# A change to a kernel

A Trainium2 kernel in raw Bass. Each change is traced through the code before it is run; then its result is given, and at the end why.

## The inputs

From the reference program:

~~~python
kernel_name = 'mk_macaron_d2_jaxref_r8_782ae7'
~~~

The reference program's inputs, by name, type and shape:

~~~text
L0_attn_hidden_states: float32 [1, 1024, 256]
L0_attn_Wq: float32 [256, 256]
L0_attn_Wk: float32 [256, 256]
L0_attn_Wv: float32 [256, 256]
L0_attn_Wo: float32 [256, 256]
L0_attn_learnable_bias: float32 [32, 128]
L0_attn_softmax_offset: float32 [32]
L0_ffn_gate_cp: float32 [2033]
L0_ffn_up_cp: float32 [2033]
L0_ffn_down_cp: float32 [2033]
L1_attn_w_q: float32 [256, 2048]
L1_attn_w_kv: float32 [256, 1024]
L1_attn_w_dense: float32 [2048, 256]
L1_ffn_w_gate_up: float32 [2048, 256]
L1_ffn_w_proj: float32 [256, 1024]
~~~

## The kernel

This version passes the check below. Parts that the changes do not touch are left out, as marked.

~~~python
from contextlib import ExitStack
import numpy as np
import concourse.bass as bass
from concourse import mybir
F32 = mybir.dt.float32
F32R = mybir.dt.float32r
BF16 = mybir.dt.bfloat16
F16 = mybir.dt.float16
U8 = mybir.dt.uint8
U32 = mybir.dt.uint32
ALU = mybir.AluOpType
ACT = mybir.ActivationFunctionType
AX_X = mybir.AxisListType.X
P = 128
S = 1024
D = 256
TB = S // P
KT = D // P
HALF = 512
INTER = 1024
MT = INTER // P
LN_EPS = 1e-5
RMS_EPS = float(np.finfo(np.float32).eps)
BIG = float(2.0 ** 100)
LOWEST = -3.0e38
H0 = 32
D0 = D // H0
BAND = 128
GH = 4
NG = H0 // GH
ROWS = 96
H1 = 16
GR = 4
DH = 128
SCALE1 = DH ** -0.5
QG = 64
QMIN = 1e-8
NCTRL = max(16, int(INTER * D / 128.9))
NW = INTER * D
NCHUNK = NW // P
SEG_ROWS = 32
def spline_grid():
    t = np.linspace(0.0, NCTRL - 1.0, NW, dtype=np.float64)
    i = np.clip(np.floor(t).astype(np.int64), 0, NCTRL - 2)
    first = i[::P]
    f0 = t[::P] - first
    in_next = i.reshape(NCHUNK, P) > first[:, None]
    assert (i.reshape(NCHUNK, P) - first[:, None]).max() == 1
    return first, f0, in_next
def round12(a):
    b = np.asarray(a, np.float32).view(np.uint32).astype(np.uint64)
    return ((b + 0x7FF + ((b >> 12) & 1)) & 0xFFFFF000).astype(np.uint32).view(np.float32)
def shape_constants():
# ... lines 54 to 63 left out
    gtab = np.tile(g.reshape(SEG_ROWS, NCHUNK), (3, 1)).astype(np.float32)
# ... lines 65 to 90 left out
def control_rows():
    first, _, _ = spline_grid()
    row = np.arange(SEG_ROWS)
    k = row // 16 + row % 4 - 1
    return np.clip(first[None, :] + k[:, None], 0, NCTRL - 1)
def element_bytes(dt):
    return {F32: 4, F32R: 4, BF16: 2, F16: 2, U32: 4}[dt]
def build(nc, a):
    ctx = ExitStack()
    with ctx:
        def sem(name):
            return ctx.enter_context(nc.semaphore(name))
        class Zone:
            def __init__(self, at):
                self.at = at
            def __call__(self, name, shape, dt):
                n = 1
                for d in shape[1:]:
                    n *= d
                t = nc.alloc_sbuf_tensor_at(name, shape, dt, offset=self.at)
                self.at += -(-n * element_bytes(dt) // 32) * 32
                return t
        with ExitStack() as named:
            bank = [named.enter_context(nc.psum_tensor(f"bank{i}", [P, HALF], F32))[:, :] for i in range(8)]
        pair = [ctx.enter_context(nc.psum_tensor(f"pair{i}", [P, 2 * HALF], F32)) for i in range(2)]
        keep = Zone(16512)
        X = keep("X", [P, TB, D], F32)
# ... lines 118 to 147 left out
        NHR = 3
# ... lines 149 to 154 left out
        OT = z("OT", [P, KT, S], F32)
        zone_q = z.at
        QN = 1024
        QC = QN // QG
# ... lines 159 to 186 left out
        QKP = z("QKP", [P, TB, 2, H0, 24], BF16)
        V9 = z("V9", [P, TB, H0, D0], F32)
        V32 = z("V32", [P, 2, TB, GH, 32], F32)
        QX = z("QX", [P, TB, GH, ROWS], BF16)
        KX = z("KX", [P, TB, GH, ROWS], BF16)
# ... lines 192 to 197 left out
        MX = z("MX", [P, 2, TB, GH, 3], F32)
        mt = [z(f"mt{i}", [P, TB, GH], F32) for i in range(4)]
        EO = z("EO", [P, 2, TB, GH], F32)
        DEN = z("DEN", [P, TB, GH], F32)
        REC = z("REC", [P, TB, GH], F32)
        offb = z("offb", [P, H0], F32)
        WOA = z("WOA", [P, 2, KT, D], F32R)
        zone_pt = z.at
        PT = z("PT", [P, 2, GH, S], F32)
# ... lines 207 to 209 left out
        WA = z("WA", [P, 2, KT, 3 * D], F32R)
# ... lines 211 to 223 left out
        C1 = z("C1", [P, 2, DH], F32)
        CT1 = z("CT1", [P, 2, S], F32R)
        mx1 = z("mx1", [P, 2], F32)
        nm1 = z("nm1", [P, 2], F32)
# ... lines 228 to 235 left out
        for name in ("x_in w_in cst_in cst pool_cst off_in sp_cp sp_gc sp_gt sp_mask sp_a sp_b sp_wf sp_pred "
# ... lines 237 to 242 left out
                     "k_mm k_hi k_lo v_mm1 v_hi v_lo qp qp_hi qp_lo sc sc_mx sc_nm sc_exp "
                     "tp tp_hi tp_lo pv1 rec_ c1 ct ct_hi ct_lo dn dn_acc fin fin_tr out").split():
            s[name] = sem(name)
        w0_in = [sem(f"w0_in{i}") for i in range(3)]
# ... lines 247 to 251 left out
        TR_OF_SUB = [0, 1, 3, 4, 5, 6]
        SUB_OF_FFN = [0, 2, 3, 5]
# ... lines 254 to 262 left out
        def tiles2(jb):
            return [(b, max(b * HALF, jb * P), (b + 1) * HALF - max(b * HALF, jb * P)) for b in range(2) if jb * P < (b + 1) * HALF]
        first2 = [sum(GH * len(tiles2(j)) for j in range(jb)) for jb in range(TB + 1)]
        N2 = first2[TB]
        SLOTS = TB * GH
        NBAND = GH * TB + GH
        LOOK1_SLOTS = 25
        LOOK1_BEFORE = 6
        BEFORE = [("k", 1, 0), ("q", 1, 0), ("o", -1, 0)]
        TURNS = {0: ("o", -1, 1), 2: ("k", 1, 1), 3: ("q", 1, 1),
                 7: ("k", 1, 2), 9: ("q", 1, 2), 13: ("k", 1, 3), 15: ("q", 1, 3), 27: ("m", 1, 0)}
        EXPAND_SLOT = 19
        def turn(g, slot):
            kind, d, h = TURNS.get(slot, (None, -NG, 0))
            return (kind, g + d, h) if 0 <= g + d < NG else None
        def turns_before(g):
            return [(kind, g + d, h) for kind, d, h in BEFORE if 0 <= g + d < NG]
        def look1_tiles(slot):
            if slot >= LOOK1_SLOTS:
                return []
            n, b = GH * N1 - LOOK1_BEFORE, LOOK1_BEFORE
            ks = range(b) if slot < 0 else range(b + n * slot // LOOK1_SLOTS, b + n * (slot + 1) // LOOK1_SLOTS)
            return [(k // N1, k % N1) for k in ks]
        def band_of(i0, ni, jb):
            return min(2 * P - (i0 - jb * P), ni), i0 - jb * P
        def count_band(g, jb, h, c):
            n = NBAND * g
            for j in range(jb + 1):
                per_head = sum(1 for _, i0, ni in tiles2(j) if band_of(i0, ni, j)[0] > 0)
                n += per_head * (GH if j < jb else h)
            return n + sum(1 for _, i0, ni in tiles2(jb)[:c + 1] if band_of(i0, ni, jb)[0] > 0)
        QX_OPS = 3 + 5
        TQ = []
# ... lines 296 to 299 left out
            TQ += turns_before(g) + [turn(g, slot) for slot in range(SLOTS) if turn(g, slot)]
        TQ += [("o", NG - 1, 0), ("o", NG - 1, 1)]
        at_tq = {u: i for i, u in enumerate(TQ)}
        def count_tq(use):
            return sum(1 for u in TQ[:at_tq[use] + 1] if u[0] != "o")
        def wait_tq_bank(eng, use):
            i = at_tq[use]
            if i:
                kind, g, h = TQ[i - 1]
                if kind == "o":
                    eng.wait_ge(s["on"], 2 * g + h + 1)
                else:
                    eng.wait_ge(s["tq_ev"], count_tq(TQ[i - 1]))
        STEPS = H1 * TB
        RT = []
        DENSE_AT = 5
        for n in range(STEPS + 1):
            if n >= TB and n % TB == DENSE_AT:
                RT += [("d", n // TB - 1, c) for c in range(4)]
            if n >= 1:
                RT += [("t", n - 1, c) for c in range(1 if (n - 1) % TB < 4 else 2)]
        RT += [("d", H1 - 1, c) for c in range(4)]
        at_rt = {u: i for i, u in enumerate(RT)}
        def count_rt(use):
            return sum(1 for u in RT[:at_rt[use] + 1] if u[0] == use[0])
        def wait_rt_bank(eng, use):
            i = at_rt[use] - 2
            if i >= 0:
                eng.wait_ge(s["tp_lo"] if RT[i][0] == "t" else s["dn_acc"], count_rt(RT[i]))
        block = ctx.enter_context(nc.Block())
        @block.sync
# ... lines 331 to 353 left out
            def strip_first(v):
                if v >= 2:
                    sp.wait_ge(s["s1_max"], N1 * (v - 1))
                sp.dma_start(stripS[:, v % 2, :], a["band_rows"][v]).then_inc(strip_s[v % 2], 16)
            def strips_second(g):
                if g >= 2:
                    sp.wait_ge(s["s2_band"], NBAND * (g - 1))
                sp.dma_start(stripT[:, g % 2, :, :], a["band_cols"][GH * g:GH * (g + 1)].rearrange("h p c -> p h c")).then_inc(strip_t[g % 2], 16)
            def maxima_rows(g):
                sp.wait_ge(s["tq_ev"], count_tq(("m", g, 0)))
                if g == 0:
                    sp.wait_ge(s["pool_cst"], 10)
                if g >= 2:
                    sp.wait_ge(s["q_zero"], GH * (g - 1))
                for h in range(GH):
                    sp.dma_start(QT2[ROWS:ROWS + 3, g % 2, h, :], MT3[3 * h:3 * h + 3, :]).then_inc(s["m_in"], 16)
# ... lines 370 to 405 left out
        def _(pool):
# ... lines 407 to 409 left out
            def norm(n):
                for h in range(2):
                    pool.wait_ge(s["ln_veps"], 2 * n + h + 1)
                    pool.tensor_tensor(rstd[:, 4 * h:4 * h + 4], veps[:, 4 * h:4 * h + 4], mhalf[:, 4 * h:4 * h + 4], ALU.pow).then_inc(s["ln_rstd"], 1)
            def squares(g):
                for t in range(2 * MT):
                    pool.wait_ge(s["sq"], 2 * MT * g + t + 1)
                    cols = sqa[:, HALF * (t // MT):HALF * (t // MT + 1)]
                    if t % MT == 0:
                        pool.tensor_scalar(cols, sq[:, t % 2, :], 1.0, 0.0, ALU.mult, ALU.add).then_inc(s["sqa"], 1)
                    else:
                        pool.wait_ge(s["sqa"], 2 * MT * g + t)
                        pool.tensor_tensor(cols, cols, sq[:, t % 2, :], ALU.add).then_inc(s["sqa"], 1)
                pool.wait_ge(s["rms_v"], g + 1)
                pool.tensor_tensor(rms_r[:, :], rms_v[:, :], mhalf[:, :], ALU.pow).then_inc(s["rms_r"], 1)
# ... lines 425 to 458 left out
        def _(act):
            def copy(out, in_):
                return act.activation(out, in_, ACT.Copy)
            def splines():
                for j in range(13):
                    if j < 12:
                        act.wait_ge(s["sp_a"], j + 1)
                        if j >= 2:
                            act.wait_ge(s["sp_lo"], j - 1)
                        copy(wf[:, j % 2, :], bank[4 + j % 2]).then_inc(s["sp_wf"], 1)
                    if j >= 1:
                        m, c = (j - 1) // 4, (j - 1) % 4
                        act.wait_ge(s["sp_pred"], j)
                        copy(W0[:, m, 0, HALF * c:HALF * (c + 1)], wf[:, (j - 1) % 2, :]).then_inc(s["sp_hi"], 1)
            def transposed(i):
                for b in range(4):
                    act.wait_ge(s["ln_tr"], 4 * i + b + 1)
                    copy(lnH[:, b % 2, HALF * (b // 2):HALF * (b // 2 + 1)], bank[b]).then_inc(s["ln_hi"], 1)
            def ffn(f, side=None):
                base, g = 2 * MT * f, f - 2
                def finish(tc):
                    act.wait_ge(s["down"], base + MT * (tc + 1))
                    for hh in range(2):
                        copy(OT[:, hh, HALF * tc:HALF * (tc + 1)], bank[2 * tc + hh]).then_inc(s["ot"], 1)
                for t in range(2 * MT + 1):
                    if t < 2 * MT:
                        act.wait_ge(s["gate"], base + t + 1)
                        if base + t >= 2:
                            act.wait_ge(s["h"], base + t - 1)
                        act.activation(sil[:, t % 2, :], bank[4 + t % 2], ACT.Silu).then_inc(s["silu"], 1)
                    if t >= 1:
                        u = t - 1
                        act.wait_ge(s["h"], base + u + 1)
                        if base + u >= NHR:
                            act.wait_ge(s["down"], base + u - NHR + 1)
                        copy(hH[:, (base + u) % NHR, :], hf[:, u % 2, :]).then_inc(s["hhi"], 1)
                        if g >= 0:
                            if 2 * MT * g + u >= 2:
                                act.wait_ge(s["sqa"], 2 * MT * g + u - 1)
                            act.activation(sq[:, u % 2, :], hf[:, u % 2, :], ACT.Square).then_inc(s["sq"], 1)
                    if t == MT + 2:
                        finish(0)
                    if side:
                        side(t)
                finish(1)
            def attention_weights():
                act.wait_ge(s["x_new"], TB)
                act.wait_ge(s["wa_in"], 16)
                copy(WA[:, 0, :, :], wa_raw[:, :, 0:3 * D]).then_inc(s["wa_hi"], 1)
                copy(WOA[:, 0, :, :], wa_raw[:, :, 3 * D:4 * D]).then_inc(s["wa_hi"], 1)
            def qkv():
                for tb in range(TB):
                    act.wait_ge(s["v_mm"], tb + 1)
                    copy(V9[:, tb, :, :].rearrange("p h d -> p (h d)"), bank[2 + tb % 2][:, 0:D]).then_inc(s["v9"], 1)
                    act.wait_ge(s["rt2"], tb + 1)
                    copy(QKP[:, tb, :, :, 0:D0], t1[:, tb % 2, :, :, :]).then_inc(s["p_hi"], 1)
                    act.wait_ge(s["p_r1"], tb + 1)
                    copy(QKP[:, tb, :, :, D0:2 * D0], t2[:, tb % 2, :, :, :]).then_inc(s["p_mid"], 1)
            tqb = bank[5].bitcast(BF16)
            def empty_tq(use):
                kind, g, h = use
                act.wait_ge(s["tq"], count_tq(use))
                if kind == "m":
                    if g:
                        act.wait_ge(s["m_in"], 16 * GH * g)
                    copy(MT3[:, :], tqb[0:3 * GH, :]).then_inc(s["tq_ev"], 1)
                else:
                    copy((KT2 if kind == "k" else QT2)[0:ROWS, g % 2, h, :], tqb[0:ROWS, :]).then_inc(s["tq_ev"], 1)
            def maxima(g):
                act.wait_ge(s["m_ops"], 8 * (g + 1))
                act.activation(EO[:, g % 2, :, :], mt[3][:, :, :], ACT.Exp).then_inc(s["eo"], 1)
                empty_tq(("m", g, 0))
            def attention():
# ... lines 532 to 535 left out
                for g in range(NG):
# ... lines 537 to 541 left out
                    for slot in range(SLOTS):
# ... lines 543 to 554 left out
                        use = turn(g, slot)
                        if use and use[0] == "m":
                            maxima(g + 1)
                        elif use and use[0] != "o":
                            empty_tq(use)
                outputs(NG - 1)
            def outputs(g):
                act.wait_ge(s["pv"], TB * (g + 1))
                if g:
                    act.wait_ge(s["otr"], 2 * g)
                for b in range(2):
                    copy(oS[:, HALF * b:HALF * (b + 1)], bank[6 + b]).then_inc(s["acc_ev"], 1)
            def quant_abs(c):
                act.wait_ge(s["q_ops"], 9 * c + 1)
                act.activation(q_abs[:, :], q_w[:, :], ACT.Abs).then_inc(s["q_abs_"], 1)
            def quant_out(c):
                act.wait_ge(s["q_tr"], c + 1)
                src = bank[4 + c % 2].bitcast(BF16)
                if c < 4:
                    copy(WGU1[:, :, 4 * P * c:4 * P * (c + 1)], src.rearrange("p (k n) -> p k n", k=2)).then_inc(s["q_ev"], 1)
                else:
                    copy(WD1[:, :, P * (c - 4):P * (c - 3)], src.rearrange("p (k n) -> p k n", k=8)).then_inc(s["q_ev"], 1)
            def grouped():
                for t in range(16):
                    act.wait_ge(s["k_mm"], t + 1)
                    dst = KH1[:, 0, t // 2, HALF * (t % 2):HALF * (t % 2 + 1)] if t < 8 else VH1[:, 0, t - 8, :]
                    copy(dst, bank[t % 4]).then_inc(s["k_hi"], 1)
                def scores(n):
                    ib = n % TB
                    act.wait_ge(s["sc_nm"], n + 1)
                    if n >= 2:
                        act.wait_ge(s["tp"], count_rt(("t", n - 2, 0 if (n - 2) % TB < 4 else 1)))
                        act.wait_ge(s["rec_"], n - 1)
                    m = 9 * (n // TB) + 1 + ib
                    act.activation(P1[:, n % 2, 0:P * (ib + 1)], pair[m % 2][:, 0:P * (ib + 1)], ACT.Exp,
                                   bias=nm1[:, n % 2:n % 2 + 1], scale=SCALE1, accum_out=den1[:, n % 2:n % 2 + 1]).then_inc(s["sc_exp"], 1)
                for n in range(-1, STEPS + 5):
                    if 2 <= n <= STEPS + 1:
                        m = n - 2
                        for c in range(1 if m % TB < 4 else 2):
                            use = ("t", m, c)
                            act.wait_ge(s["tp"], count_rt(use))
                            if m >= 3:
                                act.wait_ge(s["pv1"], m - 2)
                            nb = min(4, m % TB + 1 - 4 * c)
                            copy(PT1[:, m % 3, 0, HALF * c:HALF * c + P * nb], bank[4 + at_rt[use] % 2][:, 0:P * nb]).then_inc(s["tp_hi"], 1)
                    if 0 <= n < STEPS:
                        scores(n)
                    if n + 1 < STEPS and (n + 1) % TB == 0:
                        h = (n + 1) // TB
                        for c in range(2):
                            act.wait_ge(s["qp"], 2 * h + c + 1)
                            copy(QH1[:, 0, HALF * c:HALF * (c + 1)], pair[9 * h % 2][:, HALF * c:HALF * (c + 1)]).then_inc(s["qp_hi"], 1)
                    if n >= 5 and (n - 5) % 4 == 3:
                        q = (n - 5) // 4
                        act.wait_ge(s["ct"], n - 4)
                        if q >= 2:
                            act.wait_ge(s["dn"], 4 * (q // 2))
                        copy(CT1[:, 0, HALF * (q % 2):HALF * (q % 2 + 1)], bank[7]).then_inc(s["ct_hi"], 1)
            splines()
            transposed(0)
            ffn(0)
            transposed(1)
            attention_weights()
            qkv()
            attention()
            transposed(2)
            transposed(3)
            ffn(1, side=lambda t: quant_abs((t - 1) // 2) if t % 2 == 1 and t < 12 else None)
            for c in range(6):
                quant_out(c)
            transposed(4)
            ffn(2)
            transposed(5)
# ... lines 629 to 632 left out
        def _(pe):
            def products(out, lhs, rhs, passes, last_kt=KT, first=True, last=True):
                todo = [(k, l, r) for k in range(last_kt) for l, r in passes]
                for i, (k, l, r) in enumerate(todo):
                    ins = pe.matmul(out, lhs(l, k), rhs(r, k), start=first and i == 0, stop=last and i == len(todo) - 1)
                return ins
            def ln(part, k, lo, n):
                return (lnH if part == 0 else lnL)[:, k, lo:lo + n]
            def splines():
                pe.wait_ge(s["cst"], 3)
                for j in range(12):
                    m, c = j // 4, j % 4
                    if c == 0:
                        pe.wait_ge(s["sp_gc"], 3 * (m + 1))
                    view = gcR[:, m % 2, :].rearrange("p (i k) -> p k i", k=KT if m < 2 else MT)
                    rhs = view[:, c // 2, HALF * (c % 2):HALF * (c % 2 + 1)] if m < 2 else view[:, 2 * c:2 * c + 2, :]
                    if j >= 2:
                        pe.wait_ge(s["sp_wf"], j - 1)
                    pe.matmul(bank[4 + j % 2], btabR[:, 0:P], rhs, start=True, stop=True).then_inc(s["sp_a"], 1)
                    if j >= 2:
                        pe.wait_ge(s["sp_pred"], j - 1)
                    pe.matmul(bank[6 + j % 2], btabR[:, P:2 * P], rhs, start=True, stop=True).then_inc(s["sp_b"], 1)
            def transposed(i, ready, per_half):
                for th in range(2):
                    pe.wait_ge(ready, per_half[th])
                    for hh in range(2):
                        for b in range(4):
                            ins = pe.transpose(bank[2 * th + hh][:, P * b:P * (b + 1)], xn[:, 4 * th + b, P * hh:P * (hh + 1)], ident)
                        ins.then_inc(s["ln_tr"], 1)
            def norm(n):
                i = TR_OF_SUB[n]
                transposed(i, s["ln_xn"], (TB * n + 4, TB * n + 8))
            def ffn(f):
                n = SUB_OF_FFN[f]
                base, g = 2 * MT * f, f - 2
                passes = PASSES3 if f < 2 else PASSES2
                def gate_up(t):
                    tc, mt_ = t // MT, t % MT
                    for m, (b, name, freed) in enumerate(((4, "gate", "silu"), (6, "up", "h"))):
                        if base + t >= 2:
                            pe.wait_ge(s[freed], base + t - 1)
                        if f < 2:
                            def lhs(p, k):
                                return W0[:, m, p, INTER * k + P * mt_:INTER * k + P * (mt_ + 1)]
                        else:
                            def lhs(p, k):
                                return WGU1[:, k, INTER * m + P * mt_:INTER * m + P * (mt_ + 1)]
                        products(bank[b + t % 2], lhs, lambda p, k: ln(p, k, HALF * tc, HALF), passes).then_inc(s[name], 1)
                def down(t):
                    tc, k = t // MT, t % MT
                    pe.wait_ge(s["hlo"], base + t + 1)
                    r = (base + t) % NHR
                    for hh in range(2):
                        for i, (l, p) in enumerate(passes):
                            w = W0[:, 2, l, D * k + P * hh:D * k + P * (hh + 1)] if f < 2 else WD1[:, k, P * hh:P * (hh + 1)]
                            ins = pe.matmul(bank[2 * tc + hh], w, (hH if p == 0 else hL)[:, r, :],
                                            start=(k == 0 and i == 0), stop=(k == MT - 1 and i == len(passes) - 1))
                    ins.then_inc(s["down"], 1)
                def back(tc):
                    pe.wait_ge(s["ot"], 4 * f + 2 * tc + 2)
                    for b in range(2):
                        for q in range(2):
                            for hh in range(2):
                                tb = 2 * b + q
                                ins = pe.transpose(bank[2 * tc + b][:, D * q + P * hh:D * q + P * (hh + 1)],
                                                   OT[:, hh, HALF * tc + P * tb:HALF * tc + P * (tb + 1)], ident)
                        ins.then_inc(s["yt"], 1)
                pe.wait_ge(s["ln_lo"], 4 * TR_OF_SUB[n] + 4)
                if f == 0:
                    pe.wait_ge(s["sp_lo"], 12)
                for t in range(2 * MT + 2):
                    if t < 2 * MT:
                        gate_up(t)
                    if t >= 2:
                        down(t - 2)
                    if t == MT + 4:
                        back(0)
                if g >= 0:
                    pe.wait_ge(s["sqa"], 2 * MT * (g + 1))
                    pe.wait_ge(s["silu"], base + 2 * MT)
                    for tb in range(TB):
                        ins = pe.matmul(bank[4][:, tb:tb + 1], sqa[:, P * tb:P * (tb + 1)], ones[:, 0:1], start=True, stop=True)
                    ins.then_inc(s["rs"], 1)
                back(1)
            def qkv():
                pe.wait_ge(s["ln_lo"], 4 * TR_OF_SUB[1] + 4)
                pe.wait_ge(s["wa_lo"], 2)
                for tb in range(TB):
                    if tb >= 2:
                        pe.wait_ge(s["rt1"], 3 * (tb - 1))
                    products(bank[tb % 2], lambda p, k: ln(p, k, P * tb, P), lambda p, k: WA[:, p, k, 0:2 * D], PASSES3).then_inc(s["qk_mm"], 1)
                    if tb >= 2:
                        pe.wait_ge(s["v9"], tb - 1)
                    products(bank[2 + tb % 2][:, 0:D], lambda p, k: ln(p, k, P * tb, P), lambda p, k: WA[:, p, k, 2 * D:3 * D], PASSES3).then_inc(s["v_mm"], 1)
            tqb = bank[5].bitcast(BF16)
            def stack(use):
                kind, g, h = use
                wait_tq_bank(pe, use)
                for tb in range(TB):
                    src = {"k": KX[:, tb, h, :], "q": QX[:, tb, h, :], "m": M3[:, tb, :, :].rearrange("p h q -> p (h q)")}[kind]
                    ins = pe.transpose(tqb[0:3 * GH if kind == "m" else ROWS, P * tb:P * (tb + 1)], src, identb[:, :])
                ins.then_inc(s["tq"], 1)
# ... lines 735 to 747 left out
            def look2(g, jb, h, c):
                tiles = tiles2(jb)
                b, i0, ni = tiles[c]
                i2 = N2 * g + first2[jb] + len(tiles) * h + c
                if jb == 0 and h == 0 and c == 0:
                    pe.wait_ge(s["m_in"], 16 * GH * (g + 1))
                if i2 >= 3:
                    pe.wait_ge(s["s2_exp"], i2 - 2)
                pe.matmul(bank[2 + i2 % 3][:, 0:ni], KT2[:, g % 2, h, P * jb:P * (jb + 1)], QT2[:, g % 2, h, i0:i0 + ni],
                          start=True, stop=True).then_inc(s["s2"], 1)
# ... lines 758 to 773 left out
            def outputs(g, w):
                pe.wait_ge(s["acc_ev"], 2 * g + w + 1)
                wait_tq_bank(pe, ("o", g, w))
                for b in range(4):
                    ins = pe.transpose(bank[5][:, P * b:P * (b + 1)], oS[:, HALF * w + P * b:HALF * w + P * (b + 1)], ident)
                ins.then_inc(s["otr"], 1)
            def transposition(use):
                kind, g, h = use
                if kind == "o":
                    outputs(g, h)
                else:
                    if kind == "m":
                        pe.wait_ge(s["m_ops"], 8 * (g + 1))
                    elif h == 0:
                        pe.wait_ge(s["qx"], QX_OPS * (g + 1))
                    stack(use)
            def attention():
# ... lines 791 to 801 left out
                for g in range(NG):
# ... lines 803 to 807 left out
                    for slot in range(SLOTS):
# ... lines 809 to 815 left out
                        if len(tiles2(jb)) > 1:
                            look2(g, jb, h, 1)
                        if h % 2 and jb:
                            values(g, jb - 1, h // 2)
                        for hk in ahead[1:]:
# ... lines 821 to 825 left out
            def attention_out():
                transposed(2, s["on"], (2 * NG, 2 * NG))
                pe.wait_ge(s["ln_lo"], 4 * 2 + 4)
                for tb in range(TB):
                    ins = products(bank[4 + tb // 2][:, D * (tb % 2):D * (tb % 2 + 1)], lambda p, k: ln(p, k, P * tb, P),
                                   lambda p, k: WOA[:, p, k, :], PASSES3)
                    if tb % 2:
                        ins.then_inc(s["wo_mm"], 1)
            def quant_turn():
                for c in range(6):
                    pe.wait_ge(s["q_ops"], 9 * (c + 1))
                    if c >= 2:
                        pe.wait_ge(s["q_ev"], c - 1)
                    dst = bank[4 + c % 2].bitcast(BF16)
                    for b in range(8):
                        src = q_keep[:, c, D * (b % 4) + P * (b // 4):D * (b % 4) + P * (b // 4 + 1)] if c < 4 else q_keep[:, c, P * b:P * (b + 1)]
                        ins = pe.transpose(dst[:, P * b:P * (b + 1)], src, identb[:, :])
                    ins.then_inc(s["q_tr"], 1)
            def grouped():
# ... lines 845 to 857 left out
                def wait_pair(m):
                    if m >= 2:
                        h, i = (m - 2) // 9, (m - 2) % 9
                        if i == 0:
                            pe.wait_ge(s["qp_lo"], 2 * (h + 1))
                        else:
                            pe.wait_ge(s["sc_exp"], TB * h + i)
                def scores(n):
                    h, ib = n // TB, n % TB
                    m = 9 * h + 1 + ib
                    wait_pair(m)
                    if ib == 0:
                        pe.wait_ge(s["qp_lo"], 2 * (h + 1))
                    for c in range(1 if ib < 4 else 2):
                        nj = min(HALF, P * (ib + 1) - HALF * c)
                        out = pair[m % 2][:, HALF * c:HALF * c + nj]
                        for i, (l, r) in enumerate(PASSES3):
                            ins = pe.matmul(out, QH1[:, l, P * ib:P * (ib + 1)], KH1[:, r, h // (H1 // GR), HALF * c:HALF * c + nj],
                                            start=(i == 0), stop=(i == 2))
                    ins = pe.matmul(pair[m % 2][:, P * ib:P * (ib + 1)], identb[:, :], causalb[:, :], start=False, stop=True, skip_group_check=True)
                    ins.then_inc(s["sc"], 1)
                def dense(h):
                    pe.wait_ge(s["ct_lo"], 2 * (h + 1))
                    for c in range(4):
                        use = ("d", h, c)
                        wait_rt_bank(pe, use)
                        products(bank[4 + at_rt[use] % 2], lambda p, k: WO1[:, p, h, P * (c // 2):P * (c // 2 + 1)],
                                 lambda p, k: CT1[:, p, HALF * (c % 2):HALF * (c % 2 + 1)], PASSES3, last_kt=1).then_inc(s["dn"], 1)
                for n in range(-1, STEPS + 5):
                    h, ib = (n + 1) // TB, (n + 1) % TB
                    if n + 1 < STEPS and ib == 0:
                        wait_pair(9 * h)
                        for c in range(2):
                            products(pair[9 * h % 2][:, HALF * c:HALF * (c + 1)], lambda p, k: WQ1[:, p, k, DH * h:DH * (h + 1)],
                                     lambda p, k: ln(p, k, HALF * c, HALF), PASSES3).then_inc(s["qp"], 1)
                    elif n + 1 < STEPS:
                        scores(n + 1)
                    if n >= TB and n % TB == DENSE_AT and n < STEPS:
                        dense(n // TB - 1)
                    if 1 <= n <= STEPS:
                        m = n - 1
                        pe.wait_ge(s["sc_exp"], m + 1)
                        for c in range(1 if m % TB < 4 else 2):
                            use = ("t", m, c)
                            wait_rt_bank(pe, use)
                            for b in range(min(4, m % TB + 1 - 4 * c)):
                                ins = pe.transpose(bank[4 + at_rt[use] % 2][:, P * b:P * (b + 1)], P1[:, m % 2, HALF * c + P * b:HALF * c + P * (b + 1)], ident)
                            ins.then_inc(s["tp"], 1)
                    if 3 <= n <= STEPS + 2:
                        m = n - 3
                        pe.wait_ge(s["tp_lo"], count_rt(("t", m, 0 if m % TB < 4 else 1)))
                        if m >= 1:
                            pe.wait_ge(s["c1"], m)
                        grp = m // TB // (H1 // GR)
                        nb = m % TB + 1
                        for jb in range(nb):
                            for i, (l, r) in enumerate(PASSES3):
                                ins = pe.matmul(bank[6][:, 0:DH], PT1[:, m % 3, l, P * jb:P * (jb + 1)], VH1[:, r, jb, DH * grp:DH * (grp + 1)],
                                                start=(jb == 0 and i == 0), stop=(jb == nb - 1 and i == 2))
                        ins.then_inc(s["pv1"], 1)
                    if n >= 5:
                        m = n - 5
                        pe.wait_ge(s["c1"], m + 1)
                        if m % 4 == 0 and m:
                            pe.wait_ge(s["ct_lo"], m // 4)
                        pe.transpose(bank[7][:, P * (m % 4):P * (m % 4 + 1)], C1[:, m % 2, :], ident).then_inc(s["ct"], 1)
                    if n + 1 < STEPS and ib == 0:
                        scores(n + 1)
                dense(H1 - 1)
                pe.wait_ge(s["dn_acc"], 4 * H1)
                for b in range(4):
                    for q in range(2):
                        for hh in range(2):
                            tb = 2 * b + q
                            ins = pe.transpose(bank[b][:, D * q + P * hh:D * q + P * (hh + 1)], ACC1[:, hh, P * tb:P * (tb + 1)], ident)
                    ins.then_inc(s["fin_tr"], 1)
# ... lines 934 to 951 left out
        def _(dve):
            def constants():
                dve.wait_ge(s["cst_in"], 32)
                dve.tensor_copy(identb[:, :], ident).then_inc(s["cst"], 1)
                dve.tensor_copy(causalb[:, :], causal[:, :]).then_inc(s["cst"], 1)
            def splines():
                dve.wait_ge(s["sp_gt"], 64)
                dve.tensor_copy(btabR[:, :], btab[:, :]).then_inc(s["cst"], 1)
                def coefficients(m):
                    dve.wait_ge(w0_in[m], 48)
                    if m:
                        dve.wait_ge(s["sp_gc"], 3 * m)
                    dve.tensor_tensor(gc[:, :], gtab[:, :], cprow[:, m % 2, :], ALU.mult).then_inc(s["sp_gc"], 1)
                    dve.wait_ge(s["sp_gc"], 3 * m + 1)
                    if m == 2:
                        dve.wait_ge(s["sp_b"], 4)
                    dve.tensor_copy(gcR[:, m % 2, :], gc[:, :]).then_inc(s["sp_gc"], 1)
                    dve.wait_ge(s["sp_gc"], 3 * m + 2)
                    lo = gcR[SEG_ROWS:2 * SEG_ROWS, m % 2, :]
                    dve.tensor_tensor(lo, gc[SEG_ROWS:2 * SEG_ROWS, :], lo.bitcast(F32), ALU.subtract).then_inc(s["sp_gc"], 1)
                coefficients(0)
                coefficients(1)
                dve.wait_ge(s["sp_mask"], 32)
                for j in range(13):
                    if j == 5:
                        coefficients(2)
                    if j < 12:
                        m, c = j // 4, j % 4
                        dve.wait_ge(s["sp_wf"], j + 1)
                        dve.wait_ge(s["sp_b"], j + 1)
                        mask = (mask_in if m < 2 else mask_dn)[:, :].bitcast(U8)[:, HALF * c:HALF * (c + 1)]
                        dve.copy_predicated(wf[:, j % 2, :], mask, bank[6 + j % 2]).then_inc(s["sp_pred"], 1)
                    if j >= 1:
                        m, c = (j - 1) // 4, (j - 1) % 4
                        dve.wait_ge(s["sp_hi"], j)
                        cols = slice(HALF * c, HALF * (c + 1))
                        dve.tensor_tensor(W0[:, m, 1, cols], wf[:, (j - 1) % 2, :], W0[:, m, 0, cols].bitcast(F32), ALU.subtract).then_inc(s["sp_lo"], 1)
            def norm(n):
                for h in range(2):
# ... lines 991 to 1001 left out
                for h in range(2):
                    dve.wait_ge(s["ln_rstd"], 2 * n + h + 1)
                    for tb in range(4 * h, 4 * h + 4):
                        dve.tensor_scalar(xn[:, tb, :], X[:, tb, :], mv[:, tb, 0:1], rstd[:, tb:tb + 1], ALU.subtract, ALU.mult).then_inc(s["ln_xn"], 1)
                transposed(TR_OF_SUB[n])
            def transposed(i):
                for b in range(4):
                    dve.wait_ge(s["ln_hi"], 4 * i + b + 1)
                    cols = slice(HALF * (b // 2), HALF * (b // 2 + 1))
                    dve.tensor_tensor(lnL[:, b % 2, cols], bank[b], lnH[:, b % 2, cols].bitcast(F32), ALU.subtract).then_inc(s["ln_lo"], 1)
            def ffn(f, side=None):
                n = SUB_OF_FFN[f]
                base, g = 2 * MT * f, f - 2
                def add_back(tb):
                    out = bank[tb // 2][:, D * (tb % 2):D * (tb % 2 + 1)]
                    dve.scalar_tensor_tensor(out=X[:, tb, :], in0=out, scalar=0.5 if g < 0 else rms_r[:, tb:tb + 1], in1=X[:, tb, :],
                                             op0=ALU.mult, op1=ALU.add).then_inc(s["x_new"], 1)
                for t in range(2 * MT + 1):
                    if t < 2 * MT:
                        dve.wait_ge(s["silu"], base + t + 1)
                        dve.wait_ge(s["up"], base + t + 1)
                        if base + t >= 2:
                            dve.wait_ge(s["hhi"], base + t - 1)
                            dve.wait_ge(s["hlo"], base + t - 1)
                        if g >= 0 and 2 * MT * g + t >= 2:
                            dve.wait_ge(s["sq"], 2 * MT * g + t - 1)
                        dve.tensor_tensor(hf[:, t % 2, :], sil[:, t % 2, :], bank[6 + t % 2], ALU.mult).then_inc(s["h"], 1)
                    if t >= 1:
                        u = base + t - 1
                        dve.wait_ge(s["hhi"], u + 1)
                        dve.tensor_tensor(hL[:, u % NHR, :], hf[:, u % 2, :], hH[:, u % NHR, :].bitcast(F32), ALU.subtract).then_inc(s["hlo"], 1)
                    if t == MT + 5 and g < 0:
                        for tb in range(4):
                            dve.wait_ge(s["yt"], 4 * f + tb // 2 + 1)
                            add_back(tb)
                    if side:
                        side(t)
                if g >= 0:
                    dve.wait_ge(s["rs"], g + 1)
                    dve.tensor_scalar(rms_v[:, :], bank[4][:, 0:TB], 4.0 / INTER, 4.0 * RMS_EPS, ALU.mult, ALU.add).then_inc(s["rms_v"], 1)
                    dve.wait_ge(s["rms_r"], g + 1)
                for tb in range(4 if g < 0 else 0, TB):
                    dve.wait_ge(s["yt"], 4 * f + tb // 2 + 1)
                    add_back(tb)
            def attention_weights():
                for i, (dst, lo, n) in enumerate(((WA, 0, 3 * D), (WOA, 3 * D, D))):
                    dve.wait_ge(s["wa_hi"], i + 1)
                    dve.tensor_tensor(dst[:, 1, :, :], wa_raw[:, :, lo:lo + n], dst[:, 0, :, :].bitcast(F32), ALU.subtract).then_inc(s["wa_lo"], 1)
            def qkv():
                dve.wait_ge(s["off_in"], 32)
                hd = D0 // 2
                def low(tb):
                    dve.wait_ge(s["p_mid"], tb + 1)
                    dve.tensor_tensor(QKP[:, tb, :, :, 2 * D0:3 * D0], t2[:, tb % 2, :, :, :], QKP[:, tb, :, :, D0:2 * D0], ALU.subtract).then_inc(s["p_lo"], 1)
                for tb in range(TB):
                    dve.wait_ge(s["qk_mm"], tb + 1)
# ... lines 1058 to 1072 left out
                    dve.wait_ge(s["p_hi"], tb + 1)
                    dve.tensor_tensor(t2[:, tb % 2, :, :, :], t1[:, tb % 2, :, :, :], QKP[:, tb, :, :, 0:D0], ALU.subtract).then_inc(s["p_r1"], 1)
                low(TB - 1)
                dve.wait_ge(s["p_lo"], TB)
# ... lines 1077 to 1090 left out
            def band(g, jb, h):
                if jb == 0 and h == 0:
                    dve.wait_ge(strip_t[g % 2], 16 * (g // 2 + 1))
                tiles = tiles2(jb)
                for c, (b, i0, ni) in enumerate(tiles):
                    n, at = band_of(i0, ni, jb)
                    if n > 0:
                        i2 = N2 * g + first2[jb] + len(tiles) * h + c
                        dve.wait_ge(s["s2"], i2 + 1)
                        out = bank[2 + i2 % 3][:, 0:n]
                        dve.tensor_tensor(out, out, stripT[:, g % 2, h, at:at + n], ALU.add).then_inc(s["s2_band"], 1)
# ... lines 1102 to 1115 left out
            def maxima(g):
# ... lines 1117 to 1132 left out
                dve.wait_ge(s["m_ops"], b + 4)
                dve.tensor_tensor(mt[2][:, :, :], mt[0][:, :, :], M3[:, :, :, 0], ALU.subtract).then_inc(s["m_ops"], 1)
                dve.wait_ge(s["m_ops"], b + 6)
                dve.tensor_copy(M3[:, :, :, 1], mt[2][:, :, :]).then_inc(s["m_ops"], 1)
                dve.wait_ge(s["m_ops"], b + 7)
                dve.tensor_tensor(M3[:, :, :, 2], mt[2][:, :, :], M3[:, :, :, 1], ALU.subtract).then_inc(s["m_ops"], 1)
            def outputs(g, w):
                if True:
# ... lines 1141 to 1151 left out
            def attention():
# ... lines 1153 to 1158 left out
                for g in range(NG):
# ... lines 1160 to 1164 left out
                    for slot in range(SLOTS):
# ... lines 1166 to 1169 left out
                        for hk in ahead[1:]:
                            maximum(g + 1, *hk)
                        if more and slot == LOOK1_SLOTS - 1:
                            maxima(g + 1)
                        use = turn(g, slot)
                        if use and use[0] == "o":
                            outputs(use[1], use[2])
                        if slot == EXPAND_SLOT and g + 2 < NG:
                            expand(g + 2)
                for w in range(2):
                    outputs(NG - 1, w)
            def attention_out():
                transposed(2)
                for tb in range(TB):
                    dve.wait_ge(s["wo_mm"], tb // 2 + 1)
                    dve.tensor_tensor(X[:, tb, :], bank[4 + tb // 2][:, D * (tb % 2):D * (tb % 2 + 1)], X[:, tb, :], ALU.add).then_inc(s["x_new"], 1)
            def quantise(c, half):
                b = 9 * c
                w3 = q_w[:, :].rearrange("p (g e) -> p g e", e=QG)
                def wide(v):
                    return v.unsqueeze(2).broadcast_to([P, QC, QG])
                def hi3(t):
                    return t[:, :].rearrange("p (g e) -> p g e", e=QG)
# ... lines 1193 to 1209 left out
                dve.wait_ge(s["q_th2"], c + 1)
                dve.tensor_tensor(q_hi[:, :], q_hi[:, :], q_lo[:, :], ALU.subtract).then_inc(s["q_ops"], 1)
                dve.wait_ge(s["q_ops"], b + 5)
                dve.tensor_tensor(hi3(q_lo), hi3(q_hi), wide(q_s[:, :]), ALU.mult).then_inc(s["q_ops"], 1)
                dve.wait_ge(s["q_ops"], b + 6)
                dve.tensor_tensor(q_hi[:, :], q_lo[:, :], q_w[:, :], ALU.subtract).then_inc(s["q_ops"], 1)
                dve.wait_ge(s["q_ops"], b + 7)
                dve.tensor_tensor(q_keep[:, c, :], q_w[:, :], q_hi[:, :], ALU.add).then_inc(s["q_ops"], 1)
                dve.wait_ge(s["q_ops"], b + 8)
                dve.memset(q_t[:, 0, 0:1], 0.0).then_inc(s["q_ops"], 1)
            def layer1_weights(c):
                dve.wait_ge(raw_in[c % 2], 16 * (c // 2 + 1))
                if c < 2:
                    hi, lo = (WQ1[:, p, c, :] for p in range(2))
                elif c == 2:
                    hi, lo = (WKV1[:, p, :, :].rearrange("p k n -> p (k n)") for p in range(2))
                else:
                    hi, lo = (WO1[:, p, 8 * (c - 3):8 * (c - 2), :].rearrange("p e n -> p (e n)") for p in range(2))
                dve.tensor_copy(hi, w_raw[:, c % 2, :]).then_inc(s["w1_hi"], 1)
                dve.wait_ge(s["w1_hi"], c + 1)
                dve.tensor_tensor(lo, w_raw[:, c % 2, :], hi.bitcast(F32), ALU.subtract).then_inc(s["w1_lo"], 1)
            def grouped():
                for t in range(16):
                    dve.wait_ge(s["k_hi"], t + 1)
                    hi, lo = (KH1[:, p, t // 2, HALF * (t % 2):HALF * (t % 2 + 1)] if t < 8 else VH1[:, p, t - 8, :] for p in range(2))
                    dve.tensor_tensor(lo, bank[t % 4], hi, ALU.subtract).then_inc(s["k_lo"], 1)
                def scores(n):
                    ib = n % TB
                    m = 9 * (n // TB) + 1 + ib
                    dve.wait_ge(s["sc"], n + 1)
                    if n >= 2:
                        dve.wait_ge(s["sc_nm"], n - 1)
                    dve.tensor_reduce(mx1[:, n % 2:n % 2 + 1], pair[m % 2][:, 0:P * (ib + 1)], AX_X, ALU.max).then_inc(s["sc_mx"], 1)
                    dve.wait_ge(s["sc_mx"], n + 1)
                    if n >= 2:
                        dve.wait_ge(s["sc_exp"], n - 1)
                    dve.tensor_scalar(nm1[:, n % 2:n % 2 + 1], mx1[:, n % 2:n % 2 + 1], -SCALE1, None, ALU.mult).then_inc(s["sc_nm"], 1)
                def accumulate(h):
                    for c in range(4):
                        use = ("d", h, c)
                        dve.wait_ge(s["dn"], count_rt(use))
                        acc = ACC1[:, c // 2, HALF * (c % 2):HALF * (c % 2 + 1)]
                        src = bank[4 + at_rt[use] % 2]
                        if h == 0:
                            dve.tensor_copy(acc, src).then_inc(s["dn_acc"], 1)
                        else:
                            dve.wait_ge(s["dn_acc"], 4 * (h - 1) + c + 1)
                            dve.tensor_tensor(acc, src, acc, ALU.add).then_inc(s["dn_acc"], 1)
                for n in range(-1, STEPS + 5):
                    if 0 <= n < STEPS:
                        scores(n)
                    if 2 <= n <= STEPS + 1:
                        m = n - 2
                        dve.wait_ge(s["sc_exp"], m + 1)
                        if m >= 4:
                            dve.wait_ge(s["c1"], m - 3)
                        dve.reciprocal(rec1[:, m % 4:m % 4 + 1], den1[:, m % 2:m % 2 + 1]).then_inc(s["rec_"], 1)
                        for c in range(1 if m % TB < 4 else 2):
                            use = ("t", m, c)
                            dve.wait_ge(s["tp_hi"], count_rt(use))
                            nb = min(4, m % TB + 1 - 4 * c)
                            cols = slice(HALF * c, HALF * c + P * nb)
                            dve.tensor_tensor(PT1[:, m % 3, 1, cols], bank[4 + at_rt[use] % 2][:, 0:P * nb], PT1[:, m % 3, 0, cols], ALU.subtract).then_inc(s["tp_lo"], 1)
                    if n >= TB and n % TB == DENSE_AT and n < STEPS:
                        accumulate(n // TB - 1)
                    if 4 <= n <= STEPS + 3:
                        m = n - 4
                        dve.wait_ge(s["rec_"], m + 1)
                        dve.wait_ge(s["pv1"], m + 1)
                        if m >= 2:
                            dve.wait_ge(s["ct"], m - 1)
                        dve.tensor_scalar(C1[:, m % 2, :], bank[6][:, 0:DH], rec1[:, m % 4:m % 4 + 1], None, ALU.mult).then_inc(s["c1"], 1)
                    if n + 1 < STEPS and (n + 1) % TB == 0:
                        h = (n + 1) // TB
                        for c in range(2):
                            dve.wait_ge(s["qp_hi"], 2 * h + c + 1)
                            cols = slice(HALF * c, HALF * (c + 1))
                            dve.tensor_tensor(QH1[:, 1, cols], pair[9 * h % 2][:, cols], QH1[:, 0, cols], ALU.subtract).then_inc(s["qp_lo"], 1)
                    if n >= 5 and (n - 5) % 4 == 3:
                        q = (n - 5) // 4
                        dve.wait_ge(s["ct_hi"], q + 1)
                        cols = slice(HALF * (q % 2), HALF * (q % 2 + 1))
                        dve.tensor_tensor(CT1[:, 1, cols], bank[7], CT1[:, 0, cols].bitcast(F32), ALU.subtract).then_inc(s["ct_lo"], 1)
                accumulate(H1 - 1)
                for tb in range(TB):
                    dve.wait_ge(s["fin_tr"], tb // 2 + 1)
                    dve.tensor_tensor(X[:, tb, :], bank[tb // 2][:, D * (tb % 2):D * (tb % 2 + 1)], X[:, tb, :], ALU.add).then_inc(s["x_new"], 1)
            constants()
            splines()
            norm(0)
            ffn(0)
            norm(1)
            attention_weights()
            qkv()
            attention()
            attention_out()
            norm(2)
            ffn(1, side=lambda t: quantise((t - t % 2) // 2, t % 2) if t < 12 else None)
            norm(3)
            ffn(2, side=lambda t: layer1_weights(t // 3) if t % 3 == 2 and t < 15 else None)
            norm(4)
            grouped()
            norm(5)
            ffn(3)
def kernel(**inputs):
# ... lines 1315 to 1335 left out
    for n, v in arrays.items():
        arrays[n] = v = np.ascontiguousarray(v)
        aps[n] = nc.dram_tensor(n, v.shape, mybir.dt.from_np(v.dtype), kind="ExternalInput").ap()
    aps["out"] = nc.dram_tensor("out", (1, S, D), F32, kind="ExternalOutput").ap()
# ... lines 1340 to 1342 left out
~~~

## The check

Each version is built for the chip and then run in the instruction-level simulator with its race detector on. The run must end, and the outputs must be finite and agree with the reference within bounds. A version can fail by a data race, a semaphore race, a deadlock, NaN or inf, wrong values, a read of memory that it has not written, or a refusal by the build. The simulator fills memory that was never written with NaN and refuses most reads of bytes that still belong to an earlier tile.

## Change 1, to the kernel above

~~~diff
--- before.py
+++ after.py
@@ -312,7 +312,7 @@
                     eng.wait_ge(s["tq_ev"], count_tq(TQ[i - 1]))
         STEPS = H1 * TB
         RT = []
-        DENSE_AT = 5
+        DENSE_AT = 6
         for n in range(STEPS + 1):
             if n >= TB and n % TB == DENSE_AT:
                 RT += [("d", n // TB - 1, c) for c in range(4)]
@@ -588,7 +588,13 @@
                     m = 9 * (n // TB) + 1 + ib
                     act.activation(P1[:, n % 2, 0:P * (ib + 1)], pair[m % 2][:, 0:P * (ib + 1)], ACT.Exp,
                                    bias=nm1[:, n % 2:n % 2 + 1], scale=SCALE1, accum_out=den1[:, n % 2:n % 2 + 1]).then_inc(s["sc_exp"], 1)
-                for n in range(-1, STEPS + 5):
+                for n in range(-1, STEPS + 6):
+                    if n >= 6 and (n - 6) % 4 == 3:
+                        q = (n - 6) // 4
+                        act.wait_ge(s["ct"], n - 5)
+                        if q >= 2:
+                            act.wait_ge(s["dn"], 4 * (q // 2))
+                        copy(CT1[:, 0, HALF * (q % 2):HALF * (q % 2 + 1)], bank[7]).then_inc(s["ct_hi"], 1)
                     if 2 <= n <= STEPS + 1:
                         m = n - 2
                         for c in range(1 if m % TB < 4 else 2):
@@ -605,12 +611,6 @@
                         for c in range(2):
                             act.wait_ge(s["qp"], 2 * h + c + 1)
                             copy(QH1[:, 0, HALF * c:HALF * (c + 1)], pair[9 * h % 2][:, HALF * c:HALF * (c + 1)]).then_inc(s["qp_hi"], 1)
-                    if n >= 5 and (n - 5) % 4 == 3:
-                        q = (n - 5) // 4
-                        act.wait_ge(s["ct"], n - 4)
-                        if q >= 2:
-                            act.wait_ge(s["dn"], 4 * (q // 2))
-                        copy(CT1[:, 0, HALF * (q % 2):HALF * (q % 2 + 1)], bank[7]).then_inc(s["ct_hi"], 1)
             splines()
             transposed(0)
             ffn(0)
@@ -883,7 +883,7 @@
                         wait_rt_bank(pe, use)
                         products(bank[4 + at_rt[use] % 2], lambda p, k: WO1[:, p, h, P * (c // 2):P * (c // 2 + 1)],
                                  lambda p, k: CT1[:, p, HALF * (c % 2):HALF * (c % 2 + 1)], PASSES3, last_kt=1).then_inc(s["dn"], 1)
-                for n in range(-1, STEPS + 5):
+                for n in range(-1, STEPS + 6):
                     h, ib = (n + 1) // TB, (n + 1) % TB
                     if n + 1 < STEPS and ib == 0:
                         wait_pair(9 * h)
@@ -1255,7 +1255,7 @@
                         else:
                             dve.wait_ge(s["dn_acc"], 4 * (h - 1) + c + 1)
                             dve.tensor_tensor(acc, src, acc, ALU.add).then_inc(s["dn_acc"], 1)
-                for n in range(-1, STEPS + 5):
+                for n in range(-1, STEPS + 6):
                     if 0 <= n < STEPS:
                         scores(n)
                     if 2 <= n <= STEPS + 1:
@@ -1270,6 +1270,11 @@
                             nb = min(4, m % TB + 1 - 4 * c)
                             cols = slice(HALF * c, HALF * c + P * nb)
                             dve.tensor_tensor(PT1[:, m % 3, 1, cols], bank[4 + at_rt[use] % 2][:, 0:P * nb], PT1[:, m % 3, 0, cols], ALU.subtract).then_inc(s["tp_lo"], 1)
+                    if n >= 6 and (n - 6) % 4 == 3:
+                        q = (n - 6) // 4
+                        dve.wait_ge(s["ct_hi"], q + 1)
+                        cols = slice(HALF * (q % 2), HALF * (q % 2 + 1))
+                        dve.tensor_tensor(CT1[:, 1, cols], bank[7], CT1[:, 0, cols].bitcast(F32), ALU.subtract).then_inc(s["ct_lo"], 1)
                     if n >= TB and n % TB == DENSE_AT and n < STEPS:
                         accumulate(n // TB - 1)
                     if 4 <= n <= STEPS + 3:
@@ -1285,11 +1290,6 @@
                             dve.wait_ge(s["qp_hi"], 2 * h + c + 1)
                             cols = slice(HALF * c, HALF * (c + 1))
                             dve.tensor_tensor(QH1[:, 1, cols], pair[9 * h % 2][:, cols], QH1[:, 0, cols], ALU.subtract).then_inc(s["qp_lo"], 1)
-                    if n >= 5 and (n - 5) % 4 == 3:
-                        q = (n - 5) // 4
-                        dve.wait_ge(s["ct_hi"], q + 1)
-                        cols = slice(HALF * (q % 2), HALF * (q % 2 + 1))
-                        dve.tensor_tensor(CT1[:, 1, cols], bank[7], CT1[:, 0, cols].bitcast(F32), ALU.subtract).then_inc(s["ct_lo"], 1)
                 accumulate(H1 - 1)
                 for tb in range(TB):
                     dve.wait_ge(s["fin_tr"], tb // 2 + 1)
~~~

### Trace

1. The hunks in order:
   - `DENSE_AT` goes from 5 to 6. It sets where the `("d", h, c)` uses fall in `RT`, and so the banks 4/5 and the `count_rt` values.
   - ACT `grouped` loop: the range becomes `range(-1, STEPS + 6)`. The CT1 high copy from `bank[7]` (sems `ct`, `dn`, `ct_hi`) moves to the top of the trip, one trip later.
   - The old ACT block is removed.
   - PE `grouped` loop: only the range is extended.
   - DVE `grouped` loop: the range is extended.
   - DVE: the CT1 low subtract (`ct_hi`, `ct_lo`) is added before `accumulate`, one trip later.
   - The old DVE block is removed.

2. Bank rotation with the new `DENSE_AT`. STEPS is 128 and TB is 8. In `RT`, trip 14 now appends d(0,0..3) and then t(13). PE at n=14 calls `dense(0)` before its transposes of m=13, so the orders agree. DVE at n=14 subtracts t(12) and then accumulates head 0, also in `RT` order. The last in-loop dense is at n=126, h=14. The next match would be n=134, outside both the range and the guard `n < STEPS`. Head 15 comes after the loop, where `RT` also puts it.

3. Does the dense at n=14 wait on something that sits behind it?
   - t(12) has two chunks, since 12 % 8 = 4. d(0,0) waits for `tp_lo` of t(12,0) and d(0,1) for t(12,1).
   - Those come from DVE n=14, fed by ACT n=14, which needs `tp` from PE n=13 and `pv1` >= 10 from PE n=12.
   - DVE `scores(14)` needs `sc` >= 15, issued by PE at n=13.
   - d(0,2) waits for `dn_acc` of d(0,0). DVE gives that after t(12) and needs only `dn` of d(0,0).

   No loop forms here.

4. The CT1 data for that dense. The condition `(n - 6) % 4 == 3` holds at n=9 (q=0), 13 (q=1), 17 (q=2), up to 133 (q=31). `dense(0)` at PE n=14 waits `ct_lo` >= 2, and DVE gives its second at n=13. ACT n=13 waits `ct` >= 8, which PE raises with m=7 at n=12. DVE n=13 then waits `ct_hi` >= 2. All of these precede PE n=14 without needing it.

5. Does the delayed evacuation of `bank[7]` collide with the next group of transposes? PE at n=13 has m=8, and `if m % 4 == 0 and m: pe.wait_ge(s["ct_lo"], m // 4)` holds it until `ct_lo` >= 2. That is raised when DVE has finished reading the bank, and DVE itself came after the ACT read through `ct_hi`. The overwrite is ordered. Could PE n=13 block what it needs? The DVE n=13 block needs PE only through n=12: scores(13), t(11), and `ct` of 8. PE's matmuls for m=10 at n=13 want `c1` >= 10, produced by DVE n=13 after the moved subtract. The subtract needs nothing from PE n=13, so no cycle exists.

6. Reuse of CT1 halves. At q=2, n=17, ACT waits `dn` >= 4, given by dense(0) at PE n=14. At q=4, n=25, it waits for 8, given by dense(1) at n=22. At q=31, n=133, it waits for 60, given by dense(14) at n=126. The DVE low write follows ACT through `ct_hi`. The reuse is ordered and the waits can be met.

7. C1 and `bank[6]` are not moved. DVE at n writes C1 for m=n-4 after `ct` >= m-1. At n=13, m=9, this is 8, from PE n=12. The slot m%2 is therefore free. `rec1` reuse is held by `c1` >= m-3 as before.

8. The last trip on ACT and DVE. The last n is now 133. On ACT, the guards `n <= STEPS + 1` and `n < STEPS` drop the other blocks, leaving q=31: `ct` >= 128. PE's m=127 transpose at n=132 gives the 128th increment. DVE then waits `ct_hi` >= 32 and raises `ct_lo` to 32. Both engines leave their loops. The extra trip is needed there.

9. The last trip on PE.
   - Scores, dense, the P1 transposes (`1 <= n <= STEPS`) and the value matmuls (`3 <= n <= STEPS + 2`) are bounded.
   - The C1 transpose is guarded only by `if n >= 5:`. Its lines include `m = n - 5`, `pe.wait_ge(s["c1"], m + 1)`, and the transpose with `.then_inc(s["ct"], 1)`.
   - First trip: n=5, m=0, wait 1. Middle: n=69, m=64, wait 65. At n=132, the old last trip: m=127, wait 128. At the new n=133: m=128, wait 129.

10. Can `c1` reach 129? The increments come from DVE's `tensor_scalar(C1...)` under `if 4 <= n <= STEPS + 3:`, so n=4..131, m=0..127, which is 128 increments. The upper bound does not move with the loop's range. No other printed line increments `c1`, and both the PE and DVE loop bodies are fully printed. The value stops at 128 and PE stays at `wait_ge(c1, 129)`.

11. What stands behind that wait. PE cannot reach `dense(H1 - 1)`, so `dn` stays at 60. DVE is in `accumulate(H1 - 1)` waiting for `dn` >= 61. `fin_tr` never rises, and `norm(5)` and `ffn(3)` never start on DVE. ACT goes on to `transposed(5)` and waits for `ln_tr` counts that PE never issues. The output is never finished.

12. Weighing. The schedule change itself holds: the `bank[7]` overwrite, the riskiest new distance, is closed by `ct_lo`, and the bank 4/5 rotation agrees across engines. No earlier race was found. The unguarded PE trip n=133 asks for a 129th `c1` out of 128, on every schedule. The forecast is a hang near the end of the grouped attention.

Verdict before the run: it deadlocks (chance of passing: 2 in 100).

### Result

The version deadlocked.

~~~text
DeadlockException: Deadlock detected!
simulate(): machine quiescent with 12 timeline(s) still parked — deadlock:
  Core 0: PE is stuck at I-12865 (EventSemaphore, just before kernel.py:923): c1 (Sem200) is 128 and must be >= 129. Everything found on this core that adds to it has run; DVE I-18548 (TensorScalarPtr, kernel.py:1286) is the last in program order.
  Core 0: PL is stuck at I-487 (TensorTensor, kernel.py:413): ln_veps (Sem118) is 10 and must be >= 11. DVE I-18593 (TensorScalarPtr, kernel.py:1001) would add 1, but comes 24 instructions after I-18552, where DVE is stuck; 1 more instruction would add to it.
  Core 0: DVE is stuck at I-18552 (EventSemaphore, just before kernel.py:1257): dn (Sem204) is 60 and must be >= 61. PE I-12871 (Matmult, kernel.py:637) would add 1, but comes 5 instructions after I-12865, where PE is stuck; 3 more instructions would add to it.
~~~

## Trying a fix

Steps 9, 10 and 11 found this fault: PE at I-12865 waits for c1 129 while DVE's last add leaves 128. The open guard `if n >= 5:` admits trip 133; a repair has to bound it at `STEPS + 4`, where m is 127.

~~~diff
--- before.py
+++ after.py
@@ -916,5 +916,5 @@
                                                 start=(jb == 0 and i == 0), stop=(jb == nb - 1 and i == 2))
                         ins.then_inc(s["pv1"], 1)
-                    if n >= 5:
+                    if 5 <= n <= STEPS + 4:
                         m = n - 5
                         pe.wait_ge(s["c1"], m + 1)
~~~

PE now makes 128 C1 transposes, so `ct` ends at 128 and no wait exceeds `c1`. ACT and DVE still evacuate q=31 at n=133, raising `ct_lo` to 32, which `dense(15)` needs. PE's own trip 133 becomes empty, since every other block is bounded. The risk left is a race hidden behind the hang, in the final dense or the last sublayer; the counts there are unchanged, so it weighs little. Chance of passing: 95 in 100.

The patched version passed the check.

The run confirms that the guard cures this fault and that no other failure showed behind it in the simulator; the patched version was not run on a chip. The guard adds no order and gives up nothing of the change, as PE's trip 133 had no useful work. Ending PE's own range at `STEPS + 5` would serve as well. The numbers in the try agree with the printed lines.

## Why change 1 failed

The rule is from the code: a wait above the total of all increments never ends, whatever the schedule. Before the change, the shared range was the missing upper bound of PE's transpose block. It ended at n=132, where the wait was for 128, exactly what DVE's bounded block supplies.

A chip would be harmed too (not run): the Trainium skill's page on debugging hangs lists an unsatisfiable semaphore wait among the usual causes.

The trace in hindsight. The forecast was right. Steps 9 and 10 decided it.

One side remark in step 11 is false: "ACT goes on to `transposed(5)`". `TR_OF_SUB = [0, 1, 3, 4, 5, 6]` gives 5 to `norm(4)`, which DVE calls before `grouped()`; the transposes of `norm(5)` are number 6. ACT's calls after the printed `transposed(5)` are left out, so what the remark says of ACT's stop also rested on unseen lines.

A remark in step 1 is false as well: `DENSE_AT` does not set the `count_rt` value of a use, because `count_rt` counts only uses of the same kind and their order among themselves stays. This change moves no use to another bank either: each in-loop group of four dense uses moves past the two uses `t(n - 1)` of its old trip, so the dense uses shift by 2 places and those two by 4, both even. What changes is which earlier use `wait_rt_bank` waits for.

The patched version differs from the failing one only in this guard and passed. That bears out steps 3 to 7 on bank rotation, the `bank[7]` overwrite and CT1 reuse for the simulator, not for the chip.

To carry over. When a loop shared by several engines gains a trip so that a moved stage can finish, evaluate every block's guard at the new last trip. A block with only a lower bound was ended by the old range, so compare its new wait with the total its producer ever gives.
